# A change to a kernel

A Trainium2 kernel in Tile. Each change is traced through the code before it is run; then its result is given, and at the end why.

## The inputs

From the reference program:

~~~python
kernel_name = 'mk_gnn_resnorm_d4_gnn_r16_839b92'
~~~

The reference program's inputs, by name, type and shape:

~~~text
x: float32 [6250, 256]
src: int32 [106250]
dst: int32 [106250]
edge_weight: float32 [106250]
L0_gnn_w_self: float32 [256, 256]
L0_gnn_w_neigh: float32 [256, 256]
L1_gnn_W1: float32 [3, 256, 256]
L1_gnn_b1: float32 [3, 256]
L1_gnn_W2: float32 [3, 256, 256]
L1_gnn_b2: float32 [3, 256]
L1_gnn_eps: float32 [3]
L1_gnn_gamma: float32 [3, 256]
L1_gnn_beta: float32 [3, 256]
L2_gnn_W_gc: float32 [256, 256]
L2_gnn_b_gc: float32 [256]
L2_gnn_W_res: float32 [256, 256]
L2_gnn_b_res: float32 [256]
L2_gnn_Wg: float32 [256, 64]
L2_gnn_bg: float32 [64]
L2_gnn_w1: float32 [64, 256, 512]
L2_gnn_b1: float32 [64, 512]
L2_gnn_w2: float32 [64, 512, 256]
L2_gnn_b2: float32 [64, 256]
L2_gnn_gamma: float32 [256]
L2_gnn_beta: float32 [256]
L3_gnn_weight: float32 [256, 256]
L3_gnn_learnable_diag: float32 [256]
L3_gnn_bias: float32 [256]
~~~

## The kernel

This version passes the check below. Parts that the changes do not touch are left out, as marked.

~~~python
from contextlib import ExitStack
import concourse.bass as bass
import concourse.tile as tile
from concourse import mybir
from concourse._compat import with_exitstack
F32 = mybir.dt.float32
F16 = mybir.dt.float16
BF = mybir.dt.bfloat16
U8 = mybir.dt.uint8
I32 = mybir.dt.int32
U32 = mybir.dt.uint32
AF = mybir.ActivationFunctionType
OP = mybir.AluOpType
PSUM = bass.MemoryType.PSUM
DRAM = bass.MemoryType.DRAM
N = 6250
NT = 49
NP = NT * 128
LAST = N - (NT - 1) * 128
E = 106250
EP = 125
EC = E // EP
COLS = (18, 19)
WMAX = COLS[-1] * 128
NET = (E + 127) // 128
D = 256
H = 512
NX = 64
CAP = 1024
WPK = 2 * H + 4 * D + 4 + D
# ... lines 31 to 36 stand in the diff
SPARSE3 = [b for b in range(NT) if b not in DENSE3]
NG = (NT + 5) // 6
HW = NG * 64
RUN = 80
RR = NT + 2
# ... lines 42 to 47 stand in the diff
XCP = 3
VM = 8
THREE = ((0, 0), (0, 1), (1, 0))
WN = 2 * H + 4 * D
WDVE = 512
MOST = (32, 64, 64, 64)
# ... lines 54 to 56 left out
SLOTS = NX * CAP
DUMP = SLOTS
DUMPB = SLOTS + 2 * NP
class Banks:
    def __init__(self, pool, same=None, **bufs):
        self.pool, self.same, self.bufs = pool, same or {}, bufs
    def tile(self, shape, dt, name):
        name = self.same.get(name, name)
        return self.pool.tile(shape, dt, name=name, bufs=self.bufs.get(name, 1))
@with_exitstack
def tile_gnn(ctx: ExitStack, tc: tile.TileContext, x, xT, src, dst, ew,
# ... lines 68 to 76 left out
        return pool.tile(shape, dt, name=name)
# ... lines 78 to 87 left out
    ADJ = dram("ADJ", [ND, 128, NT * 128], F16)
    AGG = dram("AGG", [NP + 128, D], F32)
    REC = dram("REC", [DUMPB + 512, 2], I32)
    YT = dram("YT", [2 * NP + 128, D], F32)
    RUNS = dram("RUNS", [RUN, NT, 2 * RR], F32)
    SRT = dram("SRT", [2 * NT * (WMAX + RUN) + 2 * RR * RUN, 1], F32)
    SP = [mybir.EngineType.SP]
    cp = ctx.enter_context(tc.tile_pool(name="consts", bufs=1))
# ... lines 96 to 104 left out
    nc.gpsimd.iota(iofi, pattern=[[1, 128]], base=0, channel_multiplier=0)
    iopi = cp.tile([128, 2], I32, name="iopi")
    nc.gpsimd.iota(iopi, pattern=[[128, 2]], base=0, channel_multiplier=1)
    iof = cp.tile([128, 128], F32, name="iof")
    nc.vector.tensor_copy(iof, iofi)
    iof16 = cp.tile([128, 128], F16, name="iof16")
    nc.gpsimd.iota(iof16, pattern=[[1, 128]], base=0, channel_multiplier=0, allow_small_or_imprecise_dtypes=True)
    iop = cp.tile([128, 2], F32, name="iop")
# ... lines 113 to 117 left out
    ident = cp.tile([128, 128], F32, name="ident")
    nc.vector.tensor_scalar(ident, iof, iop[:, 0:1], None, op0=OP.is_equal)
    below16 = cp.tile([128, 128], F16, name="below16")
    nc.vector.tensor_scalar(below16, iof, iop[:, 0:1], None, op0=OP.is_gt)
    epsc = cp.tile([128, 1], F32, name="epsc")
    nc.vector.memset(epsc, EPS)
    rowm = cp.tile([128, 1], F32, name="rowm")
    nc.vector.tensor_scalar(rowm, iop[:, 0:1], float(LAST), None, op0=OP.is_lt)
    onesl = cp.tile([128, 128], F32, name="onesl")
    nc.vector.tensor_scalar(onesl, ones, rowm, None, op0=OP.mult)
# ... lines 128 to 134 stand in the diff
    vals = cp.tile([128, NT, 2], F32, name="vals")
    acc = [cp.tile([128, NX], F16, name=f"acc{i}") for i in range(2)]
    bad2_i = cp.tile([1, 1], I32, name="bad2_i")
    over = cp.tile([128, NT], F32, name="over")
    zero16 = cp.tile([128, 2 * NT], F16, name="zero16")
    nc.vector.memset(zero16, 0.0)
    recv = cp.tile([128, 2, 2], I32, name="recv")
    nc.gpsimd.iota(recv, pattern=[[NP, 2], [0, 2]], base=0, channel_multiplier=1)
    nc.gpsimd.iota(recv[:, :, 0], pattern=[[0, 2]], base=0, channel_multiplier=1)
    with tc.tile_pool(name="prep", bufs=1) as pp, tc.tile_pool(name="prep_ps", bufs=1, space=PSUM) as pps:
        di = pp.tile([EP, EC + 1], I32, name="di")
# ... lines 146 to 166 left out
        wh = pp.tile([EP, 2], F32, name="wh")
# ... lines 168 to 170 left out
        nc.tensor.matmul(whp, has, wh, start=True, stop=True)
# ... lines 172 to 191 left out
    def layers(ctx, CT):
        W = CT * 128
        WS = W + RUN
        TBL = NT * WS
        ep = ctx.enter_context(tc.tile_pool(name="edges", bufs=1))
        edges = ep.tile([128, NT, CT], I32, name="edges")
        dloc = ep.tile([128, NT, CT], F32, name="dloc")
        wgt = ep.tile([128, NT, CT], F32, name="wgt")
        slo = ep.tile([128, NT, CT], F32, name="slo")
        hix = ep.tile([128, NT, CT], F16, name="hix")
        P = {}
# ... lines 203 to 205 left out
        gps = sctx.enter_context(tc.tile_pool(name="gps", bufs=1, space=PSUM))
        sop = sctx.enter_context(tc.tile_pool(name="sop", bufs=2))
# ... lines 208 to 214 left out
        def tile_sources(pool, b):
            hi = pool.tile([128, 7, CT], I32, name="hi", bufs=2)
            nc.vector.tensor_scalar(hi, edges[:, b:b + 7, :], 7, None, op0=OP.arith_shift_right)
            nc.vector.scalar_tensor_tensor(slo[:, b:b + 7, :], hi, -128.0, edges[:, b:b + 7, :], op0=OP.mult, op1=OP.add)
            no = pool.tile([128, 7, CT], F32, name="no", bufs=2)
            nc.vector.tensor_scalar(no, dloc[:, b:b + 7, :], 127.5, 1000.0, op0=OP.is_gt, op1=OP.mult)
            nc.vector.tensor_tensor(hix[:, b:b + 7, :], hi, no, OP.add)
        def edge_loads(pool):
            for b in range(NT):
                tile_edges(b)
                if b % 7 == 6:
# ... lines 226 to 288 stand in the diff
            nc.vector.tensor_scalar(m[:, 0:1], row, NT - 0.5, float(RUN), op0=OP.is_gt, op1=OP.mult)
            nc.vector.tensor_tensor(P["step"][:, 0:1], P["step"][:, 1:2], m[:, 0:1], OP.add)
            nc.vector.tensor_scalar(m[:, 0:1], row, NT + 0.5, float(RUN), op0=OP.is_gt, op1=OP.mult)
            nc.vector.tensor_tensor(P["step"][:, 0:1], P["step"][:, 0:1], m[:, 0:1], OP.add)
# ... lines 293 to 300 stand in the diff
            P["at"] = at
            P["left"] = sop.tile([128, CT, CT], F16, name="ru_l", bufs=1)
            nc.vector.tensor_tensor(P["left"], iof16[:, :CT, None].to_broadcast([128, CT, CT]),
                                    iof16[:, None, :CT].to_broadcast([128, CT, CT]), OP.is_gt)
        def sort_stream():
            S = {}
            def ranks1(b):
                S["ha"] = one_hot(sop, hix[:, b, :], NT, "ha", 1)
            def ranks2(b):
                S["pre"] = gps.tile([128, NT], F32, name="pre")
                for c in range(CT):
                    nc.tensor.matmul(S["pre"], below16, S["ha"][:, c, :], start=(c == 0), stop=(c == CT - 1))
# ... lines 313 to 326 left out
            def places(b):
                rk = S["rk"]
                t = sop.tile([128, 6, CT], F32, name="pl", bufs=1)
                rot, neg, m, half, sp, jp = (t[:, k, :] for k in range(6))
# ... lines 331 to 347 left out
            def hots(b, a, z):
                o = one_hot(sop, S["sp"][:, a:z], RR, "so", 1)
                sv = sop.tile([128, z - a, 2, RR], F32, name="sv", bufs=1)
                for k, v in enumerate((S["v1"], wgt[:, b, :])):
                    nc.vector.tensor_tensor(sv[:, :, k, :], o, v[:, a:z, None].to_broadcast([128, z - a, RR]), OP.mult)
                S["sv"] = sv
                S["jm"] = one_hot(sop, S["jp"][:, a:z], RUN, "jm", 1, F32, iof)
            def runs(b, a, z):
                if a == 0:
                    S["run"] = gps.tile([2 * RR, RUN], F32, name="pre")
# ... lines 358 to 368 left out
            def out1(b):
                at = P["at"]
# ... lines 371 to 378 left out
                ok = sop.tile([128, 2], F32, name="ok2", bufs=2)
                n = 2 * RR
                nc.vector.tensor_tensor(ok[:n, 0:1], at[:n, 0:1], at[:n, 1:2], OP.is_le)
                nc.vector.tensor_tensor(ok[:n, 1:2], at[:n, 0:1], P["dump"][:n], OP.subtract)
                nc.vector.tensor_tensor(ok[:n, 1:2], ok[:n, 1:2], ok[:n, 0:1], OP.mult)
                nc.vector.tensor_tensor(ok[:n, 1:2], ok[:n, 1:2], P["dump"][:n], OP.add)
                ix = sop.tile([128, 1], I32, name="rix", bufs=3)
                nc.vector.tensor_copy(ix[:n], ok[:n, 1:2])
                nc.gpsimd.indirect_dma_start(
                    out=SRT, out_offset=bass.IndirectOffsetOnAxis(ap=ix[:n], axis=0), in_=run, in_offset=None)
# ... lines 389 to 418 stand in the diff
            nc.vector.tensor_copy(bb[:, 0:1], bad_i)
            nc.vector.tensor_tensor(bb[:, 1:2], bb[:, 0:1], fp, OP.add)
            nc.vector.tensor_scalar(bb[:, 1:2], bb[:, 1:2], 1.0, None, op0=OP.min)
            nc.vector.tensor_copy(bad2_i, bb[:, 1:2])
        def scales(deg):
# ... lines 424 to 429 left out
        def degree_stream(ps):
# ... lines 431 to 433 left out
            for b in range(NT):
                a = one_hot(sop, hix[:, b, :], NT, "hh", 1)
                for k in range(2 if b in DENSE else 1):
                    for c0, c1 in ((0, 10), (10, CT)):
                        if k:
                            r = one_hot(sop, dloc[:, b, c0:c1], 128, "hr", 1)
                        else:
                            r = one_hot_act(sop, slo[:, b, c0:c1], "hr", 1)
                        yield
                        for c in range(c0, c1):
                            to, w = ((hist[:, 0, :], a[:, c, :]), (hist[:, 1, b:b + 1], ones16[:, 0:1]))[k]
                            nc.tensor.matmul(to, r[:, c - c0, :], w, start=False, stop=False, skip_group_check=True)
                        yield
            deg = sop.tile([128, 2, NT], F32, name="deg", bufs=1)
            nc.vector.tensor_copy(deg, hist)
            scales(deg)
            tot = ps.tile([128, NT], F32, name="g1")
            nc.tensor.matmul(tot, ones, deg[:, 0, :], start=True, stop=True)
# ... lines 452 to 464 stand in the diff
            for k in range(2):
                nc.tensor.transpose(pt[:, k, :], rows[:, k * 128:(k + 1) * 128], ident)
            t = wk.tile([128, 2, 128], F32, name=name)
            nc.scalar.activation(t, pt, AF.Copy)
            return t
        def product(ps, pairs, n=D, name="g2"):
            p = ps.tile([128, n], F32, name=name)
            m = [(a, w, k) for a, w in pairs for k in range(2)]
            for i, (a, w, k) in enumerate(m):
                nc.tensor.matmul(p, a[:, k, :], w[:, k, :], start=(i == 0), stop=(i == len(m) - 1))
            return p
        def stats(wk, t):
            st = wk.tile([128, 6], F32, name="st")
# ... lines 478 to 491 left out
        def load(wk, t, o, name, n=D):
# ... lines 493 to 495 left out
        def split(wk, v, b, par, table, scale=1.0):
            x = P["xs"][par][b]
            nc.scalar.activation(x[:, :D], v, AF.Copy)
            vs = wk.tile([128, D], F32, name="vs")
            nc.scalar.activation(vs, v, AF.Copy, scale=LO)
            nc.vector.scalar_tensor_tensor(x[:, D:], x[:, :D], -LO, vs, op0=OP.mult, op1=OP.add)
            nc.scalar.dma_start(rows(table, 128 * b), x)
        def pre0(wk, o):
            xr = load(wk, x, o, "xr")
            xt = wk.tile([128, 2, 128], F32, name="xt")
            cols = xT[:, o:o + 128] if isinstance(o, int) else xT[:, bass.ds(o, 128)]
            nc.sync.dma_start(xt, cols.rearrange("(k p) n -> p k n", p=128))
            return xr, xt
# ... lines 509 to 515 stand in the diff
            p = product(ps, [(xt, P["w0s"]), (at, P["w0n"])])
            sq = wk.tile([128, D], F32, name="vs")
            ss = wk.tile([128, 1], F32, name="ss")
            nc.scalar.activation(sq, p, AF.Square, accum_out=ss)
            nc.scalar.activation(ss, ss, AF.Sqrt)
            nc.vector.tensor_scalar(ss, ss, 1e-12, None, op0=OP.max)
# ... lines 522 to 540 left out
        def stage1(l, tout):
            def f(wk, ps, o, agg, pre):
# ... lines 543 to 550 left out
                zt = transposed(wk, ps, z, "at")
                yield
                p1 = ps.tile([128, 2, 128], F32, name="g1")
# ... lines 554 to 589 left out
        def stage2(wk, ps, o, agg, x2):
# ... lines 591 to 602 left out
            xg = P["xs"][0][o // 128].bitcast(F32) if isinstance(o, int) else wk.tile([128, D], F32, name="y")
# ... lines 604 to 618 left out
        def route(wk, ps, b, lg):
# ... lines 620 to 626 left out
            oh = wk.tile([128, NX], F16, name="oh")
# ... lines 628 to 631 left out
            pre = ps.tile([128, NX], F32, name="g1")
# ... lines 633 to 656 left out
            for k in range(2):
                st = nc.gpsimd.indirect_dma_start(
# ... lines 659 to 681 left out
        live = []
# ... lines 683 to 689 left out
        def gathers(wk, gp, ps, table, wgt, tiles, pre, stage, degrees=False):
            f16 = table.dtype == F16
            n = 2 * D if f16 else D
            for b in tiles:
                pr = pre(wk, 128 * b)
                agg = ps.tile([128, n], F32, name="agg")
                for c in range(CT):
                    g = gp.tile([128, n], table.dtype, name="g")
                    nc.gpsimd.indirect_dma_start(
                        out=g, out_offset=None, in_=table,
                        in_offset=bass.IndirectOffsetOnAxis(ap=edges[:, b, c:c + 1], axis=0))
                    s = gp.tile([128, 128], table.dtype, name="s", bufs=6)
                    io = iof16[:, :128] if f16 else iof
                    if wgt is not None:
                        nc.vector.tensor_scalar(s, io, dloc[:, b, c:c + 1], wgt[:, b, c:c + 1],
                                                op0=OP.is_equal, op1=OP.mult)
                    else:
                        nc.vector.tensor_scalar(s, io, dloc[:, b, c:c + 1], None, op0=OP.is_equal)
                    nc.tensor.matmul(agg, s, g, start=(c == 0), stop=(c == CT - 1))
                    if degrees:
                        nc.tensor.matmul(P["hist"][:, 1, b:b + 1], s, ones16[:, 0:1], start=False, stop=False,
                                         skip_group_check=True)
                    if c == CT - 1:
                        live.append(stage(wk, ps, 128 * b, agg, pr))
                    yield
        def products(wk, ap, ps, par, pre, stage):
            for j, b in enumerate(DENSE):
                pr = pre(wk, 128 * b)
                agg = ps.tile([128, 2 * D], F32, name="agg")
                for a in range(NT):
                    if a % 7 == 0:
                        m = ap.tile([128, 7, 128], F16, name="m")
                        nc.sync.dma_start(m.rearrange("p a d -> p (a d)"), ADJ[j, :, a * 128:(a + 7) * 128])
                    nc.tensor.matmul(agg, m[:, a % 7, :], P["xs"][par][a], start=(a == 0), stop=(a == NT - 1))
# ... lines 724 to 735 stand in the diff
                    o = k * RR
                    for t0, t1, r in ((0, s + 1, s), (s + 1, NT, s + NT)):
                        if t1 > t0:
                            a = t0 * n + r - t0 + o
                            nc.vector.tensor_copy(raw[:, k, t0:t1], rf[:, a:a + (t1 - t0 - 1) * (n - 1) + 1:n - 1])
                    nc.vector.tensor_copy(raw[:, k, NT:], rt[:, s, o + NT:o + RR])
                vi = bp.tile([RUN, RR], I32, name="vi", bufs=2)
                nc.vector.tensor_scalar(vi, raw[:, 0, :], -1.0, 0.0, op0=OP.add, op1=OP.max)
                hi = bp.tile([RUN, RR], I32, name="vh", bufs=2)
                nc.vector.tensor_scalar(hi, vi, 7, None, op0=OP.arith_shift_right)
                at = bp.tile([RUN, 2, RR], F32, name="vat", bufs=2)
                nc.vector.scalar_tensor_tensor(at[:, 0, :], hi, -128.0, vi, op0=OP.mult, op1=OP.add)
# ... lines 748 to 760 stand in the diff
                    z = RR
                m = z - a
                od = bp.tile([RUN, GB, 128], F16, name="od", bufs=3)
                oh = bp.tile([RUN, GB, 128], F16, name="oh", bufs=2)
                for o, q in ((od, 1), (oh, 0)):
                    nc.vector.tensor_tensor(o[:, :m, :], iof16[:RUN, None, :].to_broadcast([RUN, m, 128]),
                                            at[:, q, a:z, None].to_broadcast([RUN, m, 128]), OP.is_equal)
                ow = bp.tile([RUN, 2, GB, 128], F16, name="ow", bufs=3)
                nc.vector.tensor_tensor(ow[:, 0, :m, :], oh[:, :m, :], w2[:, 0, a:z, None].to_broadcast([RUN, m, 128]), OP.mult)
                for i in range(m):
                    nc.scalar.activation(ow[:, 1, i, :], oh[:, i, :], AF.Copy, scale=w2[:, 1, a + i:a + i + 1])
                return a, m, od, ow
            def build(a, m, od, ow):
                pa = ps.tile([128, GB, 128], F32, name="ab")
                for i in range(m):
                    j = min(i, NT - a)
                    for h in range(2):
                        nc.tensor.matmul(pa[:, j, :], od[:, i, :], ow[:, h, i, :], start=(i == j and h == 0),
                                         stop=(h == 1 and (i != NT - a or m == 1)))
                nb = min(m, NT + 1 - a)
                ab = bp.tile([128, GB, 128], F32, name="ab", bufs=3)
                nc.scalar.activation(ab[:, :nb, :], pa[:, :nb, :], AF.Copy)
                return a, nb, ab
            groups = [(s, k) for s in DENSE3 for k in range((NT + GB - 1) // GB)]
            cols, one, two = {}, [], []
            agg = None
            for g in range(len(groups) + 2):
# ... lines 788 to 792 left out
                if 1 <= g <= len(groups):
                    s, k, a, m, od, ow = one.pop(0)
                    two.append((s, k) + build(a, m, od, ow))
                if g >= 2:
                    s, k, a, nb, ab = two.pop(0)
                    if k == 0:
                        pr = pre(wk, 128 * s)
                        agg = ps.tile([128, D], F32, name="agg")
                    for i in range(nb):
                        t = a + i if a + i < NT else s
                        nc.tensor.matmul(agg, ab[:, i, :], P["xs"][0][t].bitcast(F32), start=(a + i == 0), stop=(a + i == NT))
# ... lines 804 to 817 stand in the diff
                nc.vector.tensor_scalar(gi, hi, 43.0, None, op0=OP.mult)
                nc.vector.tensor_scalar(gi, gi, 8, None, op0=OP.arith_shift_right)
                dg = bp.tile([128, CT], F32, name="bdg")
                nc.vector.scalar_tensor_tensor(dg, gi, -6.0, hi, op0=OP.mult, op1=OP.add)
                va = bp.tile([128, CT], F32, name="bva")
                nc.vector.memset(va, 1.0)
                t = bp.tile([128, CT], F32, name="bt")
                for k in range(1, 6):
                    nc.vector.tensor_scalar(t, dg, float(k), float(16 ** k - 1), op0=OP.is_equal, op1=OP.mult)
                    nc.vector.tensor_tensor(va, va, t, OP.add)
                ky = bp.tile([128, CT], F32, name="bky")
                nc.vector.tensor_scalar(t, dloc[:, b, :], 127.5, None, op0=OP.is_lt, op1=OP.add,
                                        accum_out=got[:, 1, j:j + 1])
                nc.vector.tensor_scalar(dg, dloc[:, b, :], 127.5, 1e6, op0=OP.is_gt, op1=OP.mult)
# ... lines 832 to 838 stand in the diff
                    v = bp.tile([128, 2 * HW], BF, name="bv", bufs=4)
                    nc.vector.tensor_scalar(v, iow, ky[:, c:c + 1], None, op0=OP.is_equal)
                    for q in range(3):
# ... lines 842 to 847 stand in the diff
                for q in range(3):
                    ng = min(4, NG - 4 * q)
                    nc.vector.reduce_max(big[:, j, q:q + 1], ps_q[q][:, :ng, :], mybir.AxisListType.XY)
                    pi = bp.tile([128, 4, 128], I32, name="bpi", bufs=2)
                    nc.scalar.activation(pi[:, :ng, :], ps_q[q][:, :ng, :], AF.Copy)
                    for e in range(2):
                        dgs = bp.tile([128, 4, 128], I32, name="bds", bufs=2)
                        if e:
                            nc.vector.tensor_scalar(dgs[:, :ng, :], pi[:, :ng, :], 4, 0x0F0F0F, op0=OP.arith_shift_right,
# ... lines 857 to 860 left out
                        if ng == 4:
                            nc.scalar.activation(mv[:, 4 * q:4 * q + ng, :, e, :], by[:, :ng, 0:3, :], AF.Copy,
                                                 accum_out=got[:, 0, 5 * j + 2 * q + e:5 * j + 2 * q + e + 1])
                        elif not e:
                            nc.scalar.activation(m[:, NT - 1:, :], by[:, :ng, 0, :], AF.Copy,
                                                 accum_out=got[:, 0, 5 * j + 4:5 * j + 5])
                    yield
                nc.sync.dma_start(ADJ[j], m.rearrange("p a d -> p (a d)"))
            s2 = bp.tile([128, 2], F32, name="bs2", bufs=1)
            nc.vector.reduce_sum(s2, got, mybir.AxisListType.X)
# ... lines 871 to 876 stand in the diff
            i = 0
            for k in range(total):
                for j, (g, n) in enumerate(parts):
                    while done[j] * total < (k + 1) * n:
                        next(g, None)
                        done[j] += 1
                        i += 1
                        if i % every == 0:
                            hop()
        def slow_layer(wk, ps, table, weighted, pre, stage, src=src, dst=dst):
# ... lines 887 to 912 left out
                pb = ps.tile([128, 128], F32, name="g1")
# ... lines 914 to 932 left out
                pm = ps.tile([128, D], F32, name="g2")
# ... lines 934 to 944 left out
        def slow_degrees(wk, ps):
            deg = wk.tile([128, 2, NT], F32, name="sdeg")
            nc.vector.memset(deg, 0.0)
            with tc.For_i(0, NET * 128, 128) as i:
                no = wk.tile([128, 1], F32, name="sno")
                for k, arr in ((1, dst), (0, src)):
                    v = wk.tile([128, 1], I32, name="ssi")
                    nc.sync.dma_start(v, arr[bass.ds(i, 128)].rearrange("(p c) -> p c", c=1))
                    hi = wk.tile([128, 1], I32, name="sdi")
# ... lines 954 to 961 left out
                    r = wk.tile([128, 128], F16, name="sro")
                    nc.vector.tensor_scalar(r, iof16, lo, None, op0=OP.is_equal)
                    a = wk.tile([128, NT], F16, name="sao")
                    nc.vector.tensor_scalar(a, iof16[:, :NT], hf, None, op0=OP.is_equal)
                    p = ps.tile([128, NT], F32, name="g1")
                    nc.tensor.matmul(p, r, a, start=True, stop=True)
                    nc.vector.tensor_tensor(deg[:, k, :], deg[:, k, :], p, OP.add)
            scales(deg)
        sorting = sort_stream()
        P["scat"], P["logits"], P["next"] = [], {}, 0
        P["ep"] = bcast(cp, eps1, 3, "ep_t")
# ... lines 973 to 998 stand in the diff
                if l == 3:
                    P["Wgc"] = wload(wl, Wgc, D, "W1_t")
                    P["Wres"] = wload(wl, Wres, D, "W2_t")
                    P["Wg"] = wload(wl, Wg, NX, "Wg_t")
                    P["bx"] = bcast(wl, bgc, D, "b2_t")
                    br = bcast(wl, bres, D, "ga_t")
                    nc.vector.tensor_tensor(P["bx"], P["bx"], br, OP.add)
                    P["bg"] = bcast(wl, bg, NX, "bg_t")
                    return
                P["W1", l] = wload(wl, W1[l], D, "W1_t")
# ... lines 1009 to 1011 left out
                if l < 2:
                    big = [wk.tile([128, D], F32, name=n) for n in ("y", "x1")]
# ... lines 1014 to 1022 left out
            for l in range(4):
                pre, stage = (pre2, stage2) if l == 3 else \
                    (pre1((X1, H1, H2)[l], l), stage1(l, (H1, H2, None)[l]))
                dense = products(wk, ap, ps1, l % 2, pre, stage)
                ahead = 0
# ... lines 1028 to 1033 left out
                parts = [(dense, ND * NT - ahead),
# ... lines 1035 to 1042 left out
        for _ in sorting:
# ... lines 1044 to 1046 left out
        with tc.If(badv > 0):
            with tc.tile_pool(name="swk", bufs=1) as wk, tc.tile_pool(name="sps", bufs=1, space=PSUM) as ps:
# ... lines 1049 to 1071 left out
        with tc.tile_pool(name="mw", bufs=4) as mw, tc.tile_pool(name="mk", bufs=2) as mk, \
                tc.tile_pool(name="mps", bufs=2, space=PSUM) as ps:
            with tc.tile_pool(name="mm", bufs=1) as mm:
# ... lines 1075 to 1077 left out
                cn = ps.tile([NX, 1], F32, name="g2")
# ... lines 1079 to 1105 left out
                pe_ = ps.tile([128, 2, 4, NX], F32, name="g1")
                nc.tensor.matmul(pe_.rearrange("p n k e -> p (n k e)"), ones[:NX, :], run.rearrange("p n k e -> p (n k e)"),
                                 start=True, stop=True)
                po = ps.tile([128, 4, NX], F32, name="g2")
# ... lines 1110 to 1135 left out
                    mr = ps.tile([1, 2, 128], F32, name="pt" if k % 2 else "g2")
# ... lines 1137 to 1147 left out
            px = ps.tile([128, D], F32, name="pt")
            for b in range(8):
                nc.tensor.matmul(px, ones, ys[b], start=(b == 0), stop=(b == 7))
            base = mk.tile([128, D], F32, name="base", bufs=1)
# ... lines 1152 to 1154 left out
            def unit(kind, i, half, shared):
# ... lines 1156 to 1172 left out
                if half == 0:
                    wt = mw.tile([128, WN], F32, name="wt")
                    one = wpk[bass.ds(shared["ev"], 1)].rearrange("o p f -> (o p) f")
# ... lines 1176 to 1180 left out
                if half == 0:
                    wh = shared["wh"] = mw.tile([128, 2, WN], F16, name="wh", bufs=5)
# ... lines 1183 to 1185 left out
                wh, bb = shared["wh"], shared["bb"]
                w1 = wh[:, :, :2 * H].rearrange("p o (k h) -> p o k h", k=2)
                w2 = wh[:, :, 2 * H:].rearrange("p o (k d) -> p o k d", k=4)
# ... lines 1189 to 1192 left out
                pt = ps.tile([128, 2, 256], F32, name="pt", bufs=2)
# ... lines 1194 to 1200 left out
                p1 = ps.tile([128, 4, 256], F32, name="g1")
# ... lines 1202 to 1212 left out
                p2 = ps.tile([128, 2, D], F32, name="g2")
# ... lines 1214 to 1222 left out
                for a in range(A):
                    st = nc.gpsimd.indirect_dma_start(
# ... lines 1225 to 1229 left out
            def units(chunks):
                parts = []
# ... lines 1232 to 1258 left out
        with tc.tile_pool(name="bk", bufs=5) as bk, tc.tile_pool(name="bl", bufs=1) as bl, \
                tc.tile_pool(name="bps", bufs=1, space=PSUM) as ps, \
# ... lines 1261 to 1291 left out
            for b in range(0, NT, 7):
# ... lines 1293 to 1295 left out
                vi = bk.tile([128, 7, CT], I32, name="l3i", bufs=3)
# ... lines 1297 to 1328 left out
        with tc.tile_pool(name="wk3", bufs=2) as wk, tc.tile_pool(name="gp3", bufs=24) as gp, \
                tc.tile_pool(name="bp3", bufs=2) as bp, \
                tc.tile_pool(name="ps3", bufs=1, space=PSUM) as ps:
# ... lines 1332 to 1364 left out
    w2 = np.asarray(L2_gnn_w2).reshape(NX, 4, 128, D).transpose(0, 2, 1, 3).reshape(NX, 128, 4 * D)
# ... lines 1366 to 1380 left out
def kernel(**inputs):
    import concourse.bacc as _bacc
    from concourse.bass_utils import run_bass_kernel_spmd as _run
    data = layout(**inputs)
    nc = _bacc.Bacc("TRN2", target_bir_lowering=False, num_devices=1)
    arrays, args = {}, []
    for name in _INS:
        a = data[name]
        arrays[f"in_{name}_dram"] = a
        args.append(nc.dram_tensor(f"in_{name}_dram", a.shape, mybir.dt.from_np(a.dtype), kind="ExternalInput").ap())
    args.append(nc.dram_tensor("out_0_dram", (NP, D), F32, kind="ExternalOutput").ap())
# ... lines 1392 to 1395 left out
~~~

## The check

Each version is built for the chip and then run in the instruction-level simulator with its race detector on. The run must end, and the outputs must be finite and agree with the reference within bounds. A version can fail by a data race, a semaphore race, a deadlock, NaN or inf, wrong values, a read of memory that it has not written, or a refusal by the build. The simulator fills memory that was never written with NaN and refuses most reads of bytes that still belong to an earlier tile. Tile gives a tile its slot at its first write; tiles of one tag take their slots in the order in which the code first writes them, while other ready work may be reordered; a deadlock over slots is found when the kernel is built.

## Change 1, to the kernel above

~~~diff
--- before.py
+++ after.py
@@ -31,6 +31,11 @@
 ND = 26
 DENSE = [b for b in range(NT) if (b + 1) * ND // NT > b * ND // NT]
 SPARSE = [b for b in range(NT) if b not in DENSE]
+ND0 = 5
+DENSE0 = [DENSE[(k + 1) * ND // (ND0 + 1)] for k in range(ND0)]
+ORDER = DENSE0 + [b for b in range(NT) if b not in DENSE0]
+GB = 4
+OH_ACT = (0, 1, 2, 3, 4, 5, 6, 7, 8, 9, 10, 11, 12)
 ND3 = 12
 DENSE3 = [b for b in range(NT) if (b + 1) * ND3 // NT > b * ND3 // NT]
 WUP = 64.0
@@ -42,6 +47,7 @@
 SORT_STEPS = 10
 AHEAD = 9
 EVERY = 13
+EVERY0 = 6
 SORT_RATE = (11, 11, 13, 14)
 SIZES = (512, 256, 128, 64)
 SURE = (9, 13, 12, 40)
@@ -128,7 +134,7 @@
     prow_i = cp.tile([1, 64], I32, name="prow_i")
     bad_i = cp.tile([1, 1], I32, name="bad_i")
     more_i = cp.tile([1, 1], I32, name="more_i")
-    flags = cp.tile([128, 6], F32, name="flags")
+    flags = cp.tile([128, 8], F32, name="flags")
     nc.vector.memset(flags, 0.0)
     rs = cp.tile([128, NT, 2], F32, name="rs")
     rsl = cp.tile([128, NT], F32, name="rsl")
@@ -226,63 +232,62 @@
                     tile_sources(pool, b - 6)
                 yield
         def init_tables(pool):
-            rp = pool.tile([128, SLOTS // 128, 2], I32, name="rp", bufs=1)
+            rp = pool.tile([128, 128, 2], I32, name="rp", bufs=1)
             nc.gpsimd.memset(rp, 0)
-            nc.gpsimd.iota(rp[:, :, 1], pattern=[[0, SLOTS // 16384], [1, 128]], base=2 * NP, channel_multiplier=0)
-            nc.sync.dma_start(REC[0:SLOTS, :].rearrange("(p j) w -> p j w", p=128), rp)
+            nc.gpsimd.iota(rp[:, :, 1], pattern=[[1, 128]], base=2 * NP, channel_multiplier=0)
+            for o in range(0, SLOTS, 16384):
+                nc.sync.dma_start(REC[o:o + 16384, :].rearrange("(p j) w -> p j w", p=128), rp)
             rq = pool.tile([128, 4, 2], I32, name="rq")
             nc.gpsimd.memset(rq, 0)
             nc.gpsimd.iota(rq[:, :, 1], pattern=[[0, 4]], base=2 * NP, channel_multiplier=1)
             nc.sync.dma_start(REC[DUMPB:, :].rearrange("(p j) w -> p j w", p=128), rq)
             nc.vector.memset(acc[0], 0.0)
-        def init_sort(pool):
-            n = (2 * TBL + 127) // 128
-            z = pool.tile([128, n], F32, name="sz", bufs=1)
-            nc.vector.memset(z, 0.0)
-            nc.sync.dma_start(SRT[:128 * n, :].rearrange("(p j) w -> p (j w)", p=128), z)
         def inits(pool):
             zt = pool.tile([128, 2 * D], F32, name="zt", bufs=1)
             nc.vector.memset(zt, 0.0)
+            ns = -(-2 * TBL // 128) * 128
+            for o in range(0, ns, 65536):
+                n = min(512, (ns - o) // 128)
+                nc.sync.dma_start(SRT[o:o + 128 * n, :].rearrange("(p j) w -> p (j w)", p=128), zt[:, :n])
             for k in range(NT):
                 yield
                 if k == 4:
                     init_tables(pool)
-                if k == 8:
-                    init_sort(pool)
                 nc.sync.dma_start(YT[256 * k:256 * (k + 1), :].rearrange("(p a) d -> p (a d)", p=128), zt)
             nc.sync.dma_start(YT[2 * NP:, :], zt[:, :D])
         def one_hot(pool, v, w, name, bufs, dt=F16, io=None):
-            n = v.shape[1]
-            t = pool.tile([128, n, w], dt, name=name, bufs=bufs)
-            nc.vector.tensor_tensor(t, (iof16 if io is None else io)[:, None, :w].to_broadcast([128, n, w]),
-                                    v[:, :, None].to_broadcast([128, n, w]), OP.is_equal)
+            p, n = v.shape
+            t = pool.tile([p, n, w], dt, name=name, bufs=bufs)
+            nc.vector.tensor_tensor(t, (iof16 if io is None else io)[:p, None, :w].to_broadcast([p, n, w]),
+                                    v[:, :, None].to_broadcast([p, n, w]), OP.is_equal)
             return t
         def one_hot_act(pool, v, name, bufs):
-            n = v.shape[1]
-            t = pool.tile([128, n, 128], F16, name=name, bufs=bufs)
+            p, n = v.shape
+            t = pool.tile([p, n, 128], F16, name=name, bufs=bufs)
             for c in range(n):
-                nc.scalar.activation(t[:, c, :], iof16, AF.Square, scale=-1.0, bias=v[:, c:c + 1])
+                nc.scalar.activation(t[:, c, :], iof16[:p], AF.Square, scale=-1.0, bias=v[:, c:c + 1])
             nc.scalar.activation(t, t, AF.Relu, scale=-1.0, bias=1.0)
             return t
-        def init_runs():
-            m = sop.tile([128, 2 * RR], F32, name="ru_m", bufs=1)
-            f = sop.tile([128, 2 * RR], F32, name="ru_f", bufs=1)
-            for h in range(2):
-                o = h * RR
-                nc.vector.tensor_scalar(f[:, o:o + NT - 1], iof[:, :NT - 1], 1.0, None, op0=OP.add)
-                nc.vector.memset(f[:, o + NT - 1:o + NT], 0.0)
-                nc.vector.memset(f[:, o + NT:o + RR], 1.0)
-            P["pass"] = sop.tile([128, 2 * RR], F32, name="ru_p", bufs=1)
-            nc.vector.tensor_scalar(P["pass"], f, iop[:, 0:1], None, op0=OP.is_equal)
-            ex = sop.tile([128, 1], F32, name="ru_e", bufs=1)
+        def init_runs(pool):
+            m = pool.tile([128, 2 * RR], F32, name="ru_m", bufs=1)
+            f = pool.tile([128, 2 * RR], F32, name="ru_f", bufs=1)
+            ex = pool.tile([128, 1], F32, name="ru_e", bufs=1)
             nc.vector.tensor_scalar(ex, iop[:, 0:1], NT - 0.5, None, op0=OP.is_gt)
-            nc.vector.tensor_scalar(m, f, 0.0, ex, op0=OP.is_equal, op1=OP.mult)
-            nc.vector.tensor_tensor(P["pass"], P["pass"], m, OP.add)
+            P["pass"] = {}
+            for d in sorted({(z - a) % NT for a, z in zip(ORDER, ORDER[1:])}):
+                nc.vector.tensor_scalar(m[:, :NT], iof[:, :NT], NT - d - 0.5, float(-NT), op0=OP.is_gt, op1=OP.mult)
+                nc.vector.scalar_tensor_tensor(f[:, :NT], m[:, :NT], float(d), iof[:, :NT], op0=OP.add, op1=OP.add)
+                nc.vector.memset(f[:, NT:RR], float(d))
+                nc.vector.tensor_copy(f[:, RR:], f[:, :RR])
+                t = P["pass"][d] = sop.tile([128, 2 * RR], F32, name=f"ru_p{d}", bufs=1)
+                nc.vector.tensor_scalar(t, f, iop[:, 0:1], None, op0=OP.is_equal)
+                nc.vector.tensor_scalar(m, f, 0.0, ex, op0=OP.is_equal, op1=OP.mult)
+                nc.vector.tensor_tensor(t, t, m, OP.add)
             P["main"] = sop.tile([128, 1], F32, name="ru_k", bufs=1)
             nc.vector.tensor_scalar(P["main"], ex, -1.0, 1.0, op0=OP.mult, op1=OP.add)
-            half = sop.tile([128, 1], F32, name="ru_h", bufs=1)
+            half = pool.tile([128, 1], F32, name="ru_h", bufs=1)
             nc.vector.tensor_scalar(half, iop[:, 0:1], RR - 0.5, None, op0=OP.is_gt)
-            row = sop.tile([128, 1], F32, name="ru_r", bufs=1)
+            row = pool.tile([128, 1], F32, name="ru_r", bufs=1)
             nc.vector.scalar_tensor_tensor(row, half, float(-RR), iop[:, 0:1], op0=OP.mult, op1=OP.add)
             P["step"] = sop.tile([128, 2], F32, name="ru_c", bufs=1)
             nc.vector.tensor_scalar(P["step"][:, 1:2], half, float(TBL), None, op0=OP.mult)
@@ -293,8 +298,12 @@
             P["dump"] = sop.tile([128, 1], F32, name="ru_d", bufs=1)
             nc.vector.tensor_scalar(P["dump"], iop[:, 0:1], float(RUN), float(2 * TBL), op0=OP.mult, op1=OP.add)
             at = sop.tile([128, 2], F32, name="at", bufs=2)
-            nc.vector.tensor_scalar(m[:, 0:1], row, NT - 0.5, None, op0=OP.is_lt)
-            nc.vector.tensor_tensor(m[:, 0:1], m[:, 0:1], row, OP.mult)
+            nc.vector.tensor_scalar(m[:, 1:2], row, NT - 0.5, None, op0=OP.is_lt)
+            nc.vector.scalar_tensor_tensor(m[:, 0:1], row, float(ORDER[0]), m[:, 1:2], op0=OP.add, op1=OP.mult)
+            nc.vector.tensor_scalar(m[:, 1:2], row, NT - 0.5, float(ORDER[0]), op0=OP.is_gt, op1=OP.mult)
+            nc.vector.tensor_tensor(m[:, 0:1], m[:, 0:1], m[:, 1:2], OP.add)
+            nc.vector.tensor_scalar(m[:, 1:2], m[:, 0:1], NT - 0.5, float(-NT), op0=OP.is_gt, op1=OP.mult)
+            nc.vector.tensor_tensor(m[:, 0:1], m[:, 0:1], m[:, 1:2], OP.add)
             nc.vector.scalar_tensor_tensor(at[:, 0:1], m[:, 0:1], float(WS), P["step"][:, 0:1], op0=OP.mult, op1=OP.add)
             nc.vector.scalar_tensor_tensor(at[:, 1:2], m[:, 0:1], float(WS), P["step"][:, 1:2], op0=OP.mult, op1=OP.add)
             nc.vector.tensor_scalar(at[:, 1:2], at[:, 1:2], float(W), None, op0=OP.add)
@@ -389,30 +398,27 @@
                 S["u"], S["rs"] = u, run
             def out2(b):
                 n = 2 * RR
+                if b == ORDER[-1]:
+                    return
+                d = (ORDER[ORDER.index(b) + 1] - b) % NT
                 st = gps.tile([n, 2], F32, name="pre")
-                nc.tensor.matmul(st, P["pass"][:RR, :n], S["u"], start=True, stop=True)
+                nc.tensor.matmul(st, P["pass"][d][:RR, :n], S["u"], start=True, stop=True)
                 at = sop.tile([128, 2], F32, name="at", bufs=2)
                 nc.vector.tensor_tensor(at[:n], st, P["step"][:n], OP.add)
                 P["at"] = at
             def out3(b):
                 pt = gps.tile([RUN, 2 * RR], F32, name="pre")
                 nc.tensor.transpose(pt, S["rs"], ident[:2 * RR, :2 * RR])
-                rt = sop.tile([RUN, 2 * RR], F32, name="rt", bufs=1)
+                rt = P["rt"] = sop.tile([RUN, 2 * RR], F32, name="rt", bufs=1)
                 nc.scalar.activation(rt, pt, AF.Copy)
                 nc.sync.dma_start(RUNS[:, b, :], rt)
-            for b in range(NT):
+            for b in ORDER:
                 for f in (ranks1, ranks2, ranks3, places, hots1, runs1, hots2, runs2, out1, out2, out3):
                     f(b)
                     if f is not out1:
                         yield
             fl = sop.tile([128, 3], F32, name="fl", bufs=1)
             nc.vector.reduce_sum(fl[:, 0:1], over, mybir.AxisListType.X)
-            nc.vector.tensor_reduce(fl[:, 1:2], wgt, mybir.AxisListType.XY, OP.max)
-            nc.vector.tensor_reduce(fl[:, 2:3], wgt, mybir.AxisListType.XY, OP.min)
-            nc.vector.tensor_scalar(fl[:, 1:2], fl[:, 1:2], 60000.0 / WUP, None, op0=OP.is_gt)
-            nc.vector.tensor_scalar(fl[:, 2:3], fl[:, 2:3], -60000.0 / WUP, None, op0=OP.is_lt)
-            nc.vector.tensor_tensor(fl[:, 0:1], fl[:, 0:1], fl[:, 1:2], OP.add)
-            nc.vector.tensor_tensor(fl[:, 0:1], fl[:, 0:1], fl[:, 2:3], OP.add)
             fp = gps.tile([1, 1], F32, name="pre")
             nc.tensor.matmul(fp, ones[:, 0:1], fl[:, 0:1], start=True, stop=True)
             bb = sop.tile([1, 2], F32, name="bb", bufs=1)
@@ -452,13 +458,13 @@
             ov = sop.tile([128, NT], F32, name="ov", bufs=1)
             nc.vector.tensor_scalar(ov, tot, float(W), None, op0=OP.is_gt)
             nc.vector.reduce_sum(flags[:, 2:3], ov, mybir.AxisListType.X)
-            fp = ps.tile([1, 6], F32, name="g1")
+            fp = ps.tile([1, 8], F32, name="g1")
             nc.tensor.matmul(fp, ones[:, 0:1], flags, start=True, stop=True)
-            fs = sop.tile([1, 8], F32, name="fs", bufs=1)
-            nc.vector.tensor_scalar(fs[:, :6], fp, 0.0, None, op0=OP.not_equal)
-            nc.vector.reduce_sum(fs[:, 6:7], fs[:, :6], mybir.AxisListType.X)
-            nc.vector.tensor_scalar(fs[:, 7:8], fs[:, 6:7], 1.0, None, op0=OP.min)
-            nc.vector.tensor_copy(bad_i, fs[:, 7:8])
+            fs = sop.tile([1, 10], F32, name="fs", bufs=1)
+            nc.vector.tensor_scalar(fs[:, :8], fp, 0.0, None, op0=OP.not_equal)
+            nc.vector.reduce_sum(fs[:, 8:9], fs[:, :8], mybir.AxisListType.X)
+            nc.vector.tensor_scalar(fs[:, 9:10], fs[:, 8:9], 1.0, None, op0=OP.min)
+            nc.vector.tensor_copy(bad_i, fs[:, 9:10])
             yield
         def transposed(wk, ps, rows, name):
             pt = ps.tile([128, 2, 128], F32, name="pt")
@@ -509,7 +515,7 @@
         def stage0(wk, ps, o, agg, pre):
             xr, xt = pre
             a = wk.tile([128, D], F32, name="a")
-            nc.scalar.activation(a, agg, AF.Copy)
+            nc.scalar.activation(a, agg, AF.Copy, scale=1.0 / WUP if isinstance(o, int) and o // 128 in DENSE0 else 1.0)
             yield
             at = transposed(wk, ps, a, "at")
             yield
@@ -724,12 +730,19 @@
                     if a == NT - 1:
                         live.append(stage(wk, ps, 128 * b, agg, pr))
                     yield
+        def halves(bp, w):
+            w2 = bp.tile([RUN, 2, RR], F32, name="w2", bufs=2)
+            nc.vector.tensor_scalar(w2[:, 1, :], w, WUP, None, op0=OP.mult)
+            wh = bp.tile([RUN, RR], F16, name="wh", bufs=2)
+            nc.vector.tensor_copy(wh, w2[:, 1, :])
+            nc.vector.tensor_copy(w2[:, 0, :], wh)
+            nc.vector.tensor_tensor(w2[:, 1, :], w2[:, 1, :], w2[:, 0, :], OP.subtract)
+            return w2
         def blocks3(wk, bp, ps, pre, stage):
             rt = bp.tile([RUN, NT, 2 * RR], F32, name="rt", bufs=1)
             nc.sync.dma_start(rt, RUNS)
             rf = rt.rearrange("p t r -> p (t r)")
             n = 2 * RR
-            GB = 4
             def columns(s):
                 raw = bp.tile([RUN, 2, RR], F32, name="raw", bufs=2)
                 for k in range(2):
@@ -748,13 +761,7 @@
                 hh = bp.tile([RUN, RR], I32, name="vj", bufs=2)
                 nc.vector.tensor_scalar(hh, hi, 7, None, op0=OP.arith_shift_right)
                 nc.vector.scalar_tensor_tensor(at[:, 1, :], hh, -128.0, hi, op0=OP.mult, op1=OP.add)
-                w2 = bp.tile([RUN, 2, RR], F32, name="w2", bufs=2)
-                nc.vector.tensor_scalar(w2[:, 1, :], raw[:, 1, :], WUP, None, op0=OP.mult)
-                wh = bp.tile([RUN, RR], F16, name="wh", bufs=2)
-                nc.vector.tensor_copy(wh, w2[:, 1, :])
-                nc.vector.tensor_copy(w2[:, 0, :], wh)
-                nc.vector.tensor_tensor(w2[:, 1, :], w2[:, 1, :], w2[:, 0, :], OP.subtract)
-                return at, w2
+                return at, halves(bp, raw[:, 1, :])
             def hots(s, k, at, w2):
                 a, z = k * GB, min(k * GB + GB, NT)
                 if z == NT:
@@ -804,14 +811,79 @@
                     if k == (NT - 1) // GB:
                         live.append(stage(wk, ps, 128 * s, agg, pr))
                 yield
-        def counts(bp, ps):
+        def blocks0(wk, bp, ps, j, b, pre, stage):
+            v = P["rt"].rearrange("p (k r) -> p k r", k=2)
+            raw = bp.tile([RUN, 2, RR], F32, name="raw", bufs=1)
+            for o, n, r in ((0, b, NT - b), (b, 1, 0), (b + 1, 2, NT), (b + 3, NT - 1 - b, 1)):
+                if n:
+                    nc.vector.tensor_copy(raw[:, :, o:o + n], v[:, :, r:r + n])
+            vi = bp.tile([RUN, RR], I32, name="vi", bufs=1)
+            nc.vector.tensor_scalar(vi, raw[:, 0, :], -1.0, None, op0=OP.add)
+            hi = bp.tile([RUN, RR], I32, name="vh", bufs=1)
+            nc.vector.tensor_scalar(hi, vi, 7, None, op0=OP.arith_shift_right)
+            at = bp.tile([RUN, 2, RR], F32, name="vat", bufs=1)
+            nc.vector.scalar_tensor_tensor(at[:, 0, :], hi, -128.0, vi, op0=OP.mult, op1=OP.add)
+            nc.vector.tensor_scalar(at[:, 1, :], hi, float(-128 * b), None, op0=OP.add)
+            w2 = halves(bp, raw[:, 1, :])
+            m = bp.tile([128, NT, 128], F16, name="bm", bufs=1)
+            def hots(k):
+                a0, a1 = k * GB, min(k * GB + GB, NT)
+                xg = bp.tile([128, GB, D], F32, name="xg", bufs=3)
+                nc.sync.dma_start(xg[:, :a1 - a0, :], x[128 * a0:128 * a1, :].rearrange("(a p) d -> p a d", p=128))
+                tiles = [a for a in range(a0, a1) for _ in range(3 if a == b else 1)]
+                s0, n = a0 + (2 if a0 > b else 0), len(tiles)
+                od = one_hot(bp, at[:, 1, s0:s0 + n], 128, "od", 2)
+                oh = one_hot_act(bp, at[:, 0, s0:s0 + n], "oha", 2) if k in OH_ACT else \
+                    one_hot(bp, at[:, 0, s0:s0 + n], 128, "oh", 2)
+                ow = bp.tile([RUN, 2, GB + 2, 128], F16, name="ow", bufs=2)
+                nc.vector.tensor_tensor(ow[:, 0, :n, :], od, w2[:, 0, s0:s0 + n, None].to_broadcast([RUN, n, 128]), OP.mult)
+                for i in range(n):
+                    nc.scalar.activation(ow[:, 1, i, :], od[:, i, :], AF.Copy, scale=w2[:, 1, s0 + i:s0 + i + 1])
+                return tiles, od, oh, ow, xg
+            def build(tiles, od, oh, ow, xg):
+                a0, n = tiles[0], tiles[-1] - tiles[0] + 1
+                ab = bp.tile([128, GB, 128], F32, name="abw", bufs=2)
+                for parts, to in (((od,), m[:, a0:a0 + n, :]), ((ow[:, 0], ow[:, 1]), ab[:, :n, :])):
+                    pa = ps.tile([128, 4, 128], F32, name="bq")
+                    for i, a in enumerate(tiles):
+                        for h, r in enumerate(parts):
+                            nc.tensor.matmul(pa[:, a - a0, :], oh[:, i, :], r[:, i, :],
+                                             start=(i == tiles.index(a) and h == 0),
+                                             stop=(a not in tiles[i + 1:] and h == len(parts) - 1))
+                    nc.scalar.activation(to, pa[:, :n, :], AF.Copy)
+                return a0, n, ab, xg
+            nk = (NT + GB - 1) // GB
+            one, two = [], []
+            for g in range(nk + 2):
+                if g < nk:
+                    one.append(hots(g))
+                if 1 <= g <= nk:
+                    two.append(build(*one.pop(0)))
+                if g == nk:
+                    nc.sync.dma_start(ADJ[j], m.rearrange("p a d -> p (a d)"))
+                if g >= 2:
+                    a0, n, ab, xg = two.pop(0)
+                    if g == 2:
+                        pr = pre(wk, 128 * b)
+                        agg = ps.tile([128, D], F32, name="ag0")
+                    for i in range(n):
+                        nc.tensor.matmul(agg, ab[:, i, :], xg[:, i, :], start=(a0 + i == 0), stop=(a0 + i == NT - 1))
+                    if g == nk + 1:
+                        live.append(stage(wk, ps, 128 * b, agg, pr))
+                yield
+        def counts(wk, bp, ps, pre, stage):
             iow = bp.tile([128, 2 * HW], F16, name="iow", bufs=1)
             nc.gpsimd.iota(iow, pattern=[[1, 2 * HW]], base=-HW, channel_multiplier=0, allow_small_or_imprecise_dtypes=True)
             nd = len(DENSE)
             got = bp.tile([128, 2, 5 * nd], F32, name="got", bufs=1)
             nc.vector.memset(got, 0.0)
             big = bp.tile([128, nd, 3], F32, name="bbig", bufs=1)
+            nc.vector.memset(big, 0.0)
             for j, b in enumerate(DENSE):
+                if b in DENSE0:
+                    yield from blocks0(wk, bp, ps, j, b, pre, stage)
+                    continue
+                ahead = SORT_STEPS if j + 1 < ND and DENSE[j + 1] in DENSE0 else 0
                 hi = bp.tile([128, CT], I32, name="bhi")
                 nc.vector.tensor_scalar(hi, edges[:, b, :], 7, None, op0=OP.arith_shift_right)
                 gi = bp.tile([128, CT], I32, name="bgi")
@@ -832,7 +904,7 @@
                 nc.vector.tensor_tensor(dg, dg, dloc[:, b, :], OP.add)
                 nc.vector.scalar_tensor_tensor(ky, gi, 128.0, dg, op0=OP.mult, op1=OP.add)
                 nc.vector.tensor_scalar(ky, ky, float(-HW), None, op0=OP.add)
-                ps_q = [ps.tile([128, 4, 128], F32, name="bq", bufs=4) for q in range(3)]
+                ps_q = [ps.tile([128, 4, 128], F32, name="bq") for q in range(3)]
                 for c in range(CT):
                     r = bp.tile([128, 128], BF, name="br", bufs=4)
                     nc.vector.tensor_scalar(r, iof16[:, :128], slo[:, b, c:c + 1], va[:, c:c + 1], op0=OP.is_equal, op1=OP.mult)
@@ -842,6 +914,8 @@
                         ng = min(4, NG - 4 * q)
                         nc.tensor.matmul(ps_q[q][:, :ng, :], r, v[:, 512 * q:512 * q + 128 * ng],
                                          start=(c == 0), stop=(c == CT - 1))
+                    if ahead * c // CT != ahead * (c + 1) // CT:
+                        next(sorting)
                     yield
                 m = bp.tile([128, NT, 128], F16, name="bm", bufs=1)
                 mv = m[:, :NT - 1, :].rearrange("p (g t e) d -> p g t e d", t=3, e=2)
@@ -871,6 +945,14 @@
             nc.vector.tensor_tensor(flags[:, 4:5], s2[:, 0:1], s2[:, 1:2], OP.subtract)
             nc.vector.tensor_scalar(big, big, float(2 ** 24), None, op0=OP.is_ge)
             nc.vector.reduce_sum(flags[:, 5:6], big, mybir.AxisListType.XY)
+            for b in DENSE0:
+                nc.vector.tensor_tensor(flags[:, 6:7], flags[:, 6:7], over[:, b:b + 1], OP.add)
+            fl = bp.tile([128, 2], F32, name="fl", bufs=1)
+            nc.vector.tensor_reduce(fl[:, 0:1], wgt, mybir.AxisListType.XY, OP.max)
+            nc.vector.tensor_reduce(fl[:, 1:2], wgt, mybir.AxisListType.XY, OP.min)
+            nc.vector.tensor_scalar(fl[:, 0:1], fl[:, 0:1], 60000.0 / WUP, None, op0=OP.is_gt)
+            nc.vector.tensor_scalar(fl[:, 1:2], fl[:, 1:2], -60000.0 / WUP, None, op0=OP.is_lt)
+            nc.vector.tensor_tensor(flags[:, 7:8], fl[:, 0:1], fl[:, 1:2], OP.add)
         def weave(parts, every):
             done = [0] * len(parts)
             total = max(n for _, n in parts)
@@ -973,26 +1055,29 @@
         nc.vector.tensor_scalar(P["ep"], P["ep"], 1.0, None, op0=OP.add)
         P["b1"] = cp.tile([128, 3, 2], F32, name="b1_t")
         nc.scalar.dma_start(P["b1"], b1)
-        with tc.tile_pool(name="wk0", bufs=2) as wk, tc.tile_pool(name="gp0", bufs=22) as gp, \
+        with tc.tile_pool(name="wk0", bufs=2) as wk, tc.tile_pool(name="gp0", bufs=16) as gp, \
                 tc.tile_pool(name="bp", bufs=2) as bp, tc.tile_pool(name="ps0", bufs=1, space=PSUM) as ps:
             P["w0s"] = wload(wk, w0s, D, "w0s_t")
             P["w0n"] = wload(wk, w0n, D, "w0n_t")
-            ps0 = Banks(ps, {"g2": "pt"}, agg=2)
-            cs, ins, el = counts(bp, ps), inits(bp), edge_loads(bp)
+            ps0 = Banks(ps, {"g2": "pt"}, agg=2, bq=3)
+            cs, ins, el = counts(wk, bp, ps0, pre0, stage0), inits(bp), edge_loads(bp)
             for _ in range(AHEAD):
                 next(el)
-            weave([(gathers(wk, gp, ps0, x, wgt, range(NT), pre0, stage0), NT * CT), (cs, ND * (CT + 3)),
-                   (ins, NT), (el, 2 * NT)], 6)
+            next(ins)
+            init_runs(bp)
+            sparse0 = [b for b in range(NT) if b not in DENSE0]
+            weave([(gathers(wk, gp, ps0, x, wgt, sparse0, pre0, stage0), len(sparse0) * CT),
+                   (cs, (ND - ND0) * (CT + 3) + ND0 * ((NT + GB - 1) // GB + 2)),
+                   (ins, NT), (el, 2 * NT)], EVERY0)
             for g in (cs, ins, el):
                 for _ in g:
                     pass
             finish()
         with tc.tile_pool(name="xb", bufs=1) as xb, tc.tile_pool(name="wk", bufs=2) as wk, \
-                tc.tile_pool(name="wl", bufs=2) as wl, tc.tile_pool(name="gp", bufs=16) as gp, \
+                tc.tile_pool(name="wl", bufs=2) as wl, tc.tile_pool(name="gp", bufs=15) as gp, \
                 tc.tile_pool(name="ap", bufs=5) as ap, tc.tile_pool(name="ps", bufs=1, space=PSUM) as ps:
             P["xs"][1] = [xb.tile([128, 2 * D], F16, name=f"xb{a}") for a in range(NT)]
             ps1 = Banks(ps, agg=3)
-            init_runs()
             degs = degree_stream(ps1)
             next(degs)
             def weights(l):
~~~

### Trace

1. The hunks, in order.
- Constants: `DENSE0`, `ORDER`, `GB`, `OH_ACT`, `EVERY0`.
- `flags` 6→8 columns.
- `rp` shrinks, with four DMAs to REC. SRT is zeroed from `zt`. `one_hot*` take p partitions.
- `init_runs(pool)`: one `ru_p{d}` per d; `at` starts at `ORDER[0]`.
- `out2` and `out3` use d and `P["rt"]`; the sort runs in `ORDER`; the weight check leaves it.
- `fp`/`fs` widen; `stage0` scales by 1/WUP; `halves` is split out.
- `blocks0` is new: PSUM `bq`, `ag0`. `counts` calls `next(sorting)` and writes `flags[:, 6:8]`.
- First pool block: `bq=3`, `gp0` 16, `init_runs(bp)` moved in; `gp` 15.

2. Indices. DENSE = 1,3,5,7,9,11,13,15,16,18,20,22,24,26,28,30,32,33,35,37,39,41,43,45,47,48. The picks (k+1)·26//6 are 4,8,13,17,21, so DENSE0 = 9,16,26,33,41. The differences along ORDER are 7,10,7,8,8 (41→0), then 1 and 2, so d ∈ {1,2,7,8,10}, all below RR = 51.

3. `flags`. The memset covers 8 columns, so `flags[:, 6:7] += ...` reads zeros first. `fs` has 10 columns for indices 0..9.

4. REC. SLOTS = 65536 gives four DMAs of 128×128 rows, and column 1 keeps the value 2·NP + (j mod 128) as before.

5. SRT zeroing. The array has 2·49·2512 + 8160 = 254336 rows. For CT=19, 2·TBL = 246176 and ns = 246272. The last piece has o = 196608 and n = 388 ≤ 512. For CT=18, ns = 233728 and the last n = 290. `next(ins)` traces these DMAs before any `next(sorting)`, so the indirect writes to SRT follow them in trace order.

6. `init_runs`. `f[r] = (r+d) mod 49` for r<49, and d for the two extra rows. For d=1 this equals the old table. `at` starts at (row+9) mod 49 for main rows and at 9 for the extra rows; the old code gave row and 0 for b=0. `m` is written on `[:, :NT]` before that read, and fully before `t += m`. With the out1 lines left out, the meaning of `u` for d>1 cannot be confirmed here.

7. Pacing of the sort. Eleven functions with no yield after `out1` give 10 yields per tile, matching SORT_STEPS = 10. For j=3 (b=7), `ahead*c//CT` changes 10 times over c = 0..CT−1, ending at 10. The tenth `next` runs `out3(9)`, which sets `P["rt"]` before `blocks0` at j=4. The same holds for j = 7, 12, 16, 20, none of them in DENSE0. The `rt` tile (bufs=1) is read at the start of `blocks0`, before the next sort is traced.

8. Are edges loaded when the sort of tile 9 reads `hix[:, 9, :]`? `tile_sources(pool, 7)` is traced at el step 14; 9 steps are taken ahead.
- For CT=18 the total is 44·18 = 792, cs has 21·21 + 5·15 = 516, and el has 98.
- Step 14 is the fifth weave step of el, reached when 4·792 < (k+1)·98, so k = 32.
- j=3 starts after 63 cs steps, at k ≈ 96. The load comes first.
- The sort of 41 (j=20) starts after about 396 cs steps, k ≈ 607. The el generator has ended its 49 steps by k ≈ 320.
- `wgt` is fully loaded before the reduce at the end of `counts`.

9. `over[:, b]` for DENSE0 is read at the end of `counts`. Its writer is in the left-out sort lines; those five tiles have been sorted by then. In `degree_stream`, `flags` is read after the first block.

10. PSUM banks in the first block: `agg` 2, `pt` (with `g2`) 1, `bq` 3, `ag0` 1 ([128,256] fp32, 1 KiB, padded to a bank), and `gps` "pre" 1, now written here. The sum is 8 of 8; the old block had 2+1+4 = 7, plus `gps`. Left-out lines of `stage0` could add a tag. `counts` holds three `bq` tiles at once with bufs=3. In `build`, each `pa` is copied out straight after its matmuls, so slots come free without a cycle.

11. Column map for b=9: (0,9,40), (9,1,0), (10,2,49), (12,39,1). Run r holds tile (b+r) mod 49, so columns 0..8 are tiles 0..8, columns 9..11 are tile 9 with its two extra runs, and columns 12..50 are tiles 10..48. All 51 columns are written.
- Group k=2: tiles [8,9,9,9,10,11], s0=8, n=6 = GB+2.
- k=3: s0=14, which is tile 12.
- k=12: tile 48, s0=50, n=1, and the x rows read are 6144..6272. The printed `load` of tile 48 uses o=6144 too; the padding of x is in left-out lines.

12. Accumulation flags for k=2. `start` falls at i=0, 1, 4, 5 with h=0, into columns 0, 1, 2, 3 of one bank. The Trainium skill, "PSUM — Partial Sum Buffer", warns that a second start clears the written-bits of the whole bank. Here each group finishes before the next starts: tile 9 runs i=1..3 with no other start between. Finished data stays, since only bits are cleared. For b=16, k=4 the list is [16,16,16,17,18,19], also contiguous.

13. Operands. Does `one_hot_act` take a legal bias? `at[:, 0, c]` is fp32 on 80 partitions, against `iof16[:80]`. The matmul operands `oh`, `od`, `ow` are F16 with K=80, and `ab`, `xg` are both F32. `oh` (source low bits) is stationary, so `m` is [source, tile, dest], the layout that `products` uses as lhsT.

14. Values. The stored value is taken as dest+1 from the same `-1.0` in `blocks3`; its construction is left out.
- In `blocks3`, `at[:,0]` is the low 7 bits and `at[:,1]` is (v>>7) mod 128. In `blocks0`, `at[:,1]` = (v>>7) − 128b, which is that field when the value is src_low + 128·(128b + dloc).
- For b=41 the value is about 128·5376 = 688128, exact in fp32.
- An empty slot gives vi = −1 and hi = −1, so `at[:,1]` = −1 − 128b matches no iota value. `od` is zero and no count is added, although `oh` fires at 127.
- Relu(1 − (v−i)²) is 1 only at i=v; the largest square, 127², fits F16.
- Weights are scaled by WUP in `halves`, and `stage0` divides by WUP for DENSE0 only.

15. SBUF slots. `xg` lives from g to g+2 with bufs=3. `od`, `oha` and `ow` live g to g+1 with bufs=2, and `abw` likewise. `bm` (bufs=1) is released by the ADJ DMA at g=13. Does `pre0` now have too many live tiles, with `wk` at bufs=2? `pr` is held 13 cs steps (about 20 gather steps, roughly one tile) while gathers take more `xr`/`xt`. A later gather's load then waits on the slot freed by the dense tile's stage. That stage depends on `ag0` matmuls and `pt`, not on that load, so no cycle shows in the printed lines; the ordering by `hop` is left out. `got` stays zero for both rows at DENSE0 and `big` is now memset. The SBUF total cannot be formed; `gp0` and `rp`/`sz` shrink against the new tags.

16. Weighing. No fault was met with certainty. The possible ones rank as space at build (PSUM at exactly 8, SBUF unsummed), then a slot deadlock on `xr`/`xt`, then values through the unseen `u`. The riskiest new access is the read of `P["rt"]` in `blocks0`, closed by the tenth `next(sorting)` in the preceding dense tile. The version is expected to pass.

Verdict before the run: it passes the check (chance of passing: 62 in 100).

### Result

The version passed the check.

## Why change 1 passed

A near version read memory that it had not written, or went out of bounds:

~~~text
RuntimeError: Attempt to read data for sbuf tensor bbig_477 (id: 136) accessed memory that's partially uninitialized
~~~

From that version to this one:

~~~diff
--- before.py
+++ after.py
@@ -879,4 +879,5 @@
             nc.vector.memset(got, 0.0)
             big = bp.tile([128, nd, 3], F32, name="bbig", bufs=1)
+            nc.vector.memset(big, 0.0)
             for j, b in enumerate(DENSE):
                 if b in DENSE0:
~~~

The weakest place is `big` ([128, 26, 3]) in `counts`. Its only printed writer inside the loop is `reduce_max(big[:, j, q:q + 1], ...)`. Before the change every j of DENSE reached it, so all 78 columns were written.

The new branch `if b in DENSE0: yield from blocks0(...); continue` skips it for j = 4, 8, 13, 17, 21. That is 5 × 3 = 15 columns per partition. After the loop, `nc.vector.tensor_scalar(big, big, float(2 ** 24), None, op0=OP.is_ge)` still reads the whole tile.

The rule comes from the simulator's message: a VectorE read that covers unwritten bytes is refused. `nc.vector.memset(big, 0.0)` writes all 78 columns first, and 0 is below 2²⁴, so the skipped tiles add nothing to `flags[:, 5:6]`.

The near version lacks only that line, and its message names `bbig_477` as "partially uninitialized", which fits 63 of 78 columns written. The message names no instruction; the `is_ge` read is likely the one.

On a chip, stale values at or above 2²⁴ would likely raise `bad_i` (not run). The simulator pass settles nothing about the chip.

The trace in hindsight. Step 15 touched the deciding line only as "`big` is now memset". It did not name the `continue` that skips 15 columns, and step 16 ranked `P["rt"]` as riskiest instead.

Step 14 is false in "taken as dest+1". `at[:, 1, :]` = (vi>>7) − 128b matches 0..127 only if the stored value is src_low + 128·dest + 1, as that step's next line assumes.

The counts in steps 2, 5, 7, 8 and 11 recount correctly. Steps 6, 9, 10, 11, 14 and 15 rested on left-out lines. The pass settles step 16's doubts in the build and simulator: space, the `xr`/`xt` slots, and `u` for d > 1.

To carry over. When a change adds a `continue` or an alternate path for some loop indices, list every tile that the skipped body filled slice by slice. Check that each later whole-tile read is covered by a memset or another writer.
